# A change to a kernel

A Trainium2 kernel in raw Bass. Each change is traced through the code before it is run; then its result is given, and at the end why.

## The inputs

From the reference program:

~~~python
kernel_name = 'mk_vit_tower_postln_d1_tok_img768_r4_eac02f'
~~~

The reference program's inputs, by name, type and shape:

~~~text
x: float32 [16, 96, 96, 3]
L0_tok_W: float32 [768, 192]
L0_tok_b: float32 [192]
L0_attn_w_qkv: float32 [2304, 192]
L0_attn_w_out: float32 [192, 768]
L0_attn_b_out: float32 [192]
L0_attn_scale: float32 [12]
L0_ffn_Wr: float32 [192, 8]
L0_ffn_br: float32 [8]
L0_ffn_Wgu: float32 [8, 192, 384]
L0_ffn_bgu: float32 [8, 384]
L0_ffn_Wd: float32 [8, 192, 192]
L0_ffn_bd: float32 [8, 192]
~~~

## The kernel

This version passes the check below. Parts that the changes do not touch are left out, as marked.

~~~python
import math
import concourse.bass as bass
from concourse import mybir
from contextlib import ExitStack
D = 192
DA, DB = 128, 64
PD, NC = 768, 6
B, SEQ = 16, 36
T = B * SEQ
TH = T // 2
H, DH = 12, 64
NP = H // 2
E, FI = 8, 192
NPAIR = E // 2
NT = 3 * NPAIR
IMG = 3
GRP = IMG * SEQ
SIZES = [GRP] * (B // IMG) + [SEQ * (B % IMG)] * (B % IMG > 0)
OFFS = [GRP * g for g in range(len(SIZES))]
NG = len(SIZES)
NU = 2 * NG
TSIZES = [GRP, GRP, GRP, 124, 128]
TOFFS = [0, GRP, 2 * GRP, 3 * GRP, 3 * GRP + 124]
NTT = len(TSIZES)
LATE = 3
BANK = 512
HB = 3
LN_EPS, NORM_EPS = 1e-5, 1e-8
ALPHA, LIMIT = 1.702, 7.0
GLU_LIMIT = LIMIT / (1.0 + math.exp(-ALPHA * LIMIT))
MASKED = -2.0 ** 126
C_TOKB, C_BOUT, C_SCALE, C_BR, C_BGU, C_IOTA, C_WR, C_BD = 0, 2, 4, 10, 18, 42, 50, 66
C_SMALL = C_BD + D
TD = 96
LAST_LO = 2 * NT - 2
NACT = 6
XW = T + 2 * 128
STG = 6
STGW = 768
def vit_layer(nc, xw_in, w_qkv_a, w_qkv_b, w_out, w_gu_a, w_gu_b, w_down, small, out):
    f32, f32r, bf16, u32 = mybir.dt.float32, mybir.dt.float32r, mybir.dt.bfloat16, mybir.dt.uint32
    ALU = mybir.AluOpType
    ACT = mybir.ActivationFunctionType
    X = mybir.AxisListType.X
    ctx = ExitStack()
    with ctx:
        def sb(name, shape, dt=f32):
            return ctx.enter_context(nc.sbuf_tensor(name, shape, dt))
        def sem(name):
            return ctx.enter_context(nc.semaphore(name))
        def f(ap):
            return ap.bitcast(f32)
# ... lines 53 to 63 left out
        V = reg_x[:, 0:NG * PD].rearrange("p (g n) -> p g n", g=NG)
# ... lines 65 to 76 left out
        PT = reg_p[:, 12 * GRP:24 * GRP].rearrange("p (k n) -> p k n", k=2)
        Pr2 = sb("Pr2", [128, 6 * GRP])
        wout = sb("wout", [128, NP, D])
        sm = sb("sm", [128, C_SMALL])
# ... lines 81 to 120 left out
        lg = sb("lg", [128, 8])
# ... lines 122 to 127 left out
        ps = ctx.enter_context(nc.psum_tensor("ps", [128, 8, BANK], f32))
        def halves(bank):
            return ps[:, bank:bank + 2, 0:TH]
        def two(ap):
            return ap.rearrange("p (a n) -> p a n", a=2)
        def probabilities(u):
            return (Pr[:, 0], Pr[:, 1], Pr2)[u % 3]
        def o_tiles(g):
            if g < LATE:
                return oT[:, g % 2, :, 0:SIZES[g]]
            o = OFFS[g] - OFFS[LATE]
            return qk[:, NP:2 * NP, o:o + SIZES[g]]
        def o_stationary(i, m):
            if i < LATE:
                return oT[:, i % 2, m, 0:TSIZES[i]]
            o = TOFFS[i] - TOFFS[LATE]
            return qk[:, NP + m, o:o + TSIZES[i]]
        W_BATCH = [(0, 1, 2), (3, 4)]
# ... lines 146 to 148 left out
        (s_filler, s_fill, s_sel, s_const, s_smprep, s_smhi, s_xhi, s_xlo, s_whi, s_wlod, s_wlop, s_tok, s_hthi, s_htlo, s_hb,
# ... lines 150 to 154 left out
         s_zst, s_zmv, s_zve, s_zrstd, s_znb, s_res) = [
            sem(n) for n in (
                "s_filler s_fill s_sel s_const s_smprep s_smhi s_xhi s_xlo s_whi s_wlod s_wlop s_tok s_hthi s_htlo s_hb "
                "s_qk s_sq s_raw s_ssq s_ssk s_fold s_root s_eps0 s_rec0 s_r0 s_nln s_r s_v s_vev s_qn s_kn0 s_kn "
                "s_s s_mx s_sub s_e s_sum s_rinv s_p s_pt s_ptev s_pv s_oev s_op "
                "s_st s_mv s_ve s_rstd s_h1 s_ht s_h1hi s_h1lo s_lgm s_lg s_top s_gap s_ti s_idx s_egap "
                "s_rs s_p1 s_far s_p2 s_w2 s_wt s_w2hi s_w2lo "
                "s_gm s_um s_bm s_glu s_u s_b s_act s_ahi s_alo s_alod s_dn s_z s_zd s_zt s_zs "
# ... lines 163 to 167 left out
        P_GU = [(6, 7), (8, 9), (11, 12), (14, 15)]
        P_WD = [10, 13, 16]
# ... lines 170 to 174 left out
        def raw_piece(k):
            return stage[:, k % STG, :]
        def arrival(k):
            return s_piece[k], 16 * len(pieces[k])
        def gu_place(s):
            return (s + 3) % NPAIR
        def piece_dst(k):
            if k < 6:
                return wqkv[:, k // 2, k % 2]
            s = [i for i in range(NPAIR) if k in P_GU[i]][0]
            return wgu[:, gu_place(s), P_GU[s].index(k)]
        def lo_done(k):
            return (s_wlod, k + 1) if k < 2 else (s_wlop, w_count(k))
        def w_count(k):
            return k - 1 + sum(1 for i in P_WD if i <= k)
        uses = [("qk", m) for m in range(10)] + [("sum", 0), ("qk", 10), ("qk", 11), ("v", 0), ("v", 1), ("sum", 1)]
        uses += [("v", g) for g in range(2, NG)]
        slot = {use: 2 * (n % 4) for n, use in enumerate(uses)}
        def slot_read(use):
            n = uses.index(use)
            if n < 4:
                return None
            kind, j = uses[n - 4]
            return {"qk": s_raw, "sum": s_root, "v": s_vev}[kind], j + 1
        def s_bank(u):
            return 2 * (u % 2)
        O_BANK = 6
        L_BANK, HT_COL, LG_COL = 7, 0, 500
        ACC = 4
        B_BANK = O_BANK
        def ht_bank(g):
            return O_BANK if g < 2 else L_BANK
        def wt_bank(b):
            return (O_BANK, L_BANK)[b]
        def place(n):
            return n if n < Z0_AT else n + 1
        Z0_AT = NT + 4
        def e_bank(n):
            return 2 * (place(n) % 2)
        def z_bank(a):
            return 2 * ((Z0_AT if a == 0 else 2 * NT + 1) % 2)
        block = ctx.enter_context(nc.Block())
        @block.sync
        def _(sp):
            for c in range(NC):
                sp.dma_start(xs[:, c], xw_in[c]).then_inc(s_x[c], 16)
                if c == 0:
                    sp.dma_start(sm[:, :], small).then_inc(s_small, 16)
            for k in range(len(pieces)):
                if k >= STG:
# ... lines 225 to 234 left out
        def _(pool):
# ... lines 236 to 240 left out
            def fill(ap, base, pattern, value, n):
                pool.wait_ge(s_sel, n)
                nc.gpsimd.affine_select(out=ap, in_=ap, compare_op=ALU.not_equal, fill=value, base=base,
                                        pattern=pattern, channel_multiplier=1).then_inc(s_sel, 1)
# ... lines 245 to 254 left out
            for i, row in enumerate((0, E, 32, 32 + E)):
                fill(onehot3, -row, [[-1, E], [0, 128]], 1.0, 7 + i)
            def w_lo(k):
                pool.wait_ge(*arrival(k))
                pool.wait_ge(s_whi, k + 1)
                raw = raw_piece(k)
                if k in P_WD:
                    c = 4 * P_WD.index(k)
                    raw = raw.rearrange("p (c n) -> p c n", c=4)
                    nc.gpsimd.tensor_tensor(wd[:, c:c + 4, 256:384], raw[:, :, 0:DA], f(wd[:, c:c + 4, 0:DA]),
                                            ALU.subtract).then_inc(s_wlop, 1)
                    nc.gpsimd.tensor_tensor(wd[:, c:c + 4, 192:256], raw[:, :, DA:D], f(wd[:, c:c + 4, 128:192]),
                                            ALU.subtract).then_inc(s_wlop, 1)
                else:
                    dst = piece_dst(k)
                    if k >= 8:
                        pool.wait_ge(s_v, NG)
                    nc.gpsimd.tensor_tensor(dst[:, 1, :], raw, f(dst[:, 0, :]), ALU.subtract).then_inc(s_wlop, 1)
            def add_square(m):
                pool.wait_ge(s_sq, m + 1)
                if m > 7:
                    pool.wait_ge(s_ssk, m - 7)
                nc.gpsimd.tensor_tensor(ss[:, 1], ss[:, 1], sq[:, m % 3], ALU.add).then_inc(s_ssk, 1)
# ... lines 278 to 281 left out
            def k_norm(g):
                n, o = SIZES[g], OFFS[g]
                kk = qk[:, NP:2 * NP, o:o + n]
                if g == 1:
                    pool.wait_ge(s_r, 2)
                    pool.wait_ge(s_raw, 12)
                nc.gpsimd.tensor_tensor(kk, kk, rnorm[:, 1:2, o:o + n].to_broadcast([128, NP, n]),
                                        ALU.mult).then_inc(s_kn, 1)
            def probs(u):
                n = SIZES[u // 2]
                pool.wait_ge(s_rinv, u + 1)
                pp = probabilities(u)[0:n, 0:6 * n].rearrange("p (h j) -> p h j", h=6)
                nc.gpsimd.tensor_tensor(pp, pp, rinv[0:n, u % 2, :].unsqueeze(2).to_broadcast([n, 6, n]),
                                        ALU.mult).then_inc(s_p, 1)
            def root(g, n, ve, done):
                pool.wait_ge(ve, g + 1)
                nc.gpsimd.tensor_tensor(rstd[0:n, :], var_e[0:n, :], half[0:n, :], ALU.pow).then_inc(done, 1)
            def gap_exp(g):
                n = TSIZES[g]
                pool.wait_ge(s_gap, g + 1)
                nc.gpsimd.tensor_tensor(rt[0:n, 3:4], euler[0:n, :], rt[0:n, 2:3], ALU.pow).then_inc(s_egap, 1)
            def z_root(a):
                pool.wait_ge(s_zve, a + 1)
                nc.gpsimd.tensor_tensor(zrstd[0:TD, a, :], zvar[0:TD, a, :], half[0:TD, :].to_broadcast([TD, 3]),
                                        ALU.pow).then_inc(s_zrstd, 1)
            def act_lo(n):
                pool.wait_ge(s_ahi, n + 1)
                nc.gpsimd.tensor_tensor(acts[:, n % NACT, 1], act_f[:, n % 4], f(acts[:, n % NACT, 0]),
                                        ALU.subtract).then_inc(s_alo, 1)
            pool.wait_ge(s_qn, 1)
            w_lo(6)
            pool.wait_ge(s_kn0, 1)
            w_lo(7)
            k_norm(1)
            for k in range(0, NU):
                if k in (5, 7, 9):
                    root(k // 2 - 2, TSIZES[k // 2 - 2], s_ve, s_rstd)
                probs(k)
                if k in (0, 2, 4, 6):
                    k_norm(2 + k // 2)
                if k >= 7 and k % 2 == 1:
                    gap_exp(k // 2 - 3)
                if k in (1, 3, 5):
                    w_lo(8 + k // 2)
                if k >= 7:
                    w_lo(k + 4)
            root(3, TSIZES[3], s_ve, s_rstd)
            w_lo(16)
            act_lo(0)
            act_lo(1)
            act_lo(2)
            root(4, TSIZES[4], s_ve, s_rstd)
            act_lo(3)
            act_lo(4)
            act_lo(5)
            gap_exp(3)
            act_lo(6)
            gap_exp(4)
            for n in range(7, LAST_LO):
                act_lo(n)
                if n == NT + 8:
                    z_root(0)
            z_root(1)
        @block.scalar
        def _(act):
            def x_hi(c):
                act.wait_ge(s_x[c], 16)
                nc.scalar.activation(xw[:, c, 0, :], xs[:, c, :], ACT.Copy).then_inc(s_xhi, 1)
            def w_hi(k):
                act.wait_ge(*arrival(k))
                raw = raw_piece(k)
                if k in P_WD:
                    c = 4 * P_WD.index(k)
                    dst = wd[:, c:c + 4, 0:D]
                    raw = raw.rearrange("p (c n) -> p c n", c=4)
                else:
                    dst = piece_dst(k)[:, 0, :]
                    if k >= 8:
                        act.wait_ge(s_v, NG)
                nc.scalar.activation(dst, raw, ACT.Copy).then_inc(s_whi, 1)
            act.wait_ge(s_small, 16)
            nc.scalar.activation(small_hi[:, :], sm[:, C_WR:C_SMALL], ACT.Copy).then_inc(s_smhi, 1)
            for c in range(1, NC):
                x_hi(c)
            w_hi(0)
            w_hi(1)
            for t in range(2):
                act.wait_ge(s_tok, t + 1)
                nc.scalar.activation(two(hT[:, t]), halves(4 + 2 * t), ACT.Identity,
                                     bias=sm[:, C_TOKB + t:C_TOKB + t + 1]).then_inc(s_hthi, 1)
            def h_bias(t):
                act.wait_ge(s_htlo, t + 1)
                act.wait_ge(s_smprep, 4)
                nc.scalar.activation(two(hb[:, t]), halves(4 + 2 * t), ACT.Identity,
                                     bias=tbo[:, t:t + 1]).then_inc(s_hb, 1)
            h_bias(0)
            h_bias(1)
            def square(m):
                act.wait_ge(s_qk, m + 1)
                if 4 <= m % NP:
                    act.wait_ge(s_ssk if m >= NP else s_ssq, m % NP - 3)
                elif m > NP:
                    act.wait_ge(s_ssq, 5)
                dst = ss[:, m // NP] if m % NP == 0 else sq[:, m % 3]
                nc.scalar.activation(two(dst), halves(slot["qk", m]), ACT.Square).then_inc(s_sq, 1)
            def root(t):
                act.wait_ge(s_fold, t + 1)
                nc.scalar.activation(two(rnorm[:, t]), halves(slot["sum", t]), ACT.Sqrt).then_inc(s_root, 1)
            def first_root(t):
                act.wait_ge(s_rec0, t + 1)
                nc.scalar.activation(rnorm[:, t, 0:GRP], rnorm[:, t, 0:GRP], ACT.Sqrt).then_inc(s_r0, 1)
            def norm_ln(t):
                act.wait_ge(s_root, t + 1)
                nc.scalar.activation(rnorm[:, t, GRP:T], rnorm[:, t, GRP:T], ACT.Ln, bias=small_eps[:, :])\
                    .then_inc(s_nln, 1)
            def norm_exp(t):
                act.wait_ge(s_nln, t + 1)
                nc.scalar.activation(rnorm[:, t, GRP:T], rnorm[:, t, GRP:T], ACT.Exp, scale=-0.5).then_inc(s_r, 1)
            def v_evac(g):
                n = SIZES[g]
                act.wait_ge(s_v, g + 1)
                if g >= 1:
                    act.wait_ge(s_vev, g)
                nc.scalar.activation(V[0:n, g].rearrange("p (a n) -> p a n", a=2),
                                     ps[0:n, slot["v", g]:slot["v", g] + 2, 0:PD // 2], ACT.Copy).then_inc(s_vev, 1)
# ... lines 407 to 426 left out
            def exps(u):
                n = SIZES[u // 2]
                act.wait_ge(s_sub, u + 1)
                if u >= 3:
                    act.wait_ge(s_pt, u - 2)
                b = s_bank(u)
                nc.scalar.activation(probabilities(u)[0:n, 0:6 * n].rearrange("p (b n) -> p b n", b=2),
                                     ps[0:n, b:b + 2, 0:HB * n], ACT.Exp).then_inc(s_e, 1)
            def pt_evac(u):
                n = SIZES[u // 2]
                act.wait_ge(s_pt, u + 1)
                if u >= 2:
                    act.wait_ge(s_pv, u - 1)
                nc.scalar.activation(PT[0:n, u % 2, 0:6 * n].rearrange("p (b n) -> p b n", b=2),
                                     ps[0:n, 4:6, 0:HB * n], ACT.Copy).then_inc(s_ptev, 1)
            def o_evac(u):
                g, j = divmod(u, 2)
                n = SIZES[g]
                act.wait_ge(s_pv, u + 1)
                if g == 2:
                    act.wait_ge(s_op, 1)
                nc.scalar.activation(o_tiles(g)[:, 3 * j:3 * j + 3, :],
                                     ps[:, O_BANK, 0:HB * n].rearrange("p (m n) -> p m n", m=3), ACT.Copy)\
                    .then_inc(s_oev, 1)
            def h1_evac(g):
                n, o = TSIZES[g], TOFFS[g]
                act.wait_ge(s_ht, g + 1)
                nc.scalar.activation(h1T[:, 0:2, o:o + n],
                                     ps[:, ht_bank(g), HT_COL:HT_COL + 2 * n].rearrange("p (k n) -> p k n", k=2),
                                     ACT.Copy).then_inc(s_h1hi, 1)
            def choose(g):
                n = TSIZES[g]
                iota = sm[0:n, C_IOTA:C_IOTA + 8]
                act.wait_ge(s_ti, g + 1)
                if g >= 1:
                    act.wait_ge(s_w2, 2 * g)
                nc.scalar.activation(rt[0:n, 0:2], top_i[0:n, 0:2], ACT.Copy).then_inc(s_idx, 1)
                act.wait_ge(s_idx, g + 1)
                for j in range(2):
                    nc.scalar.activation(far[0:n, j, :], iota, ACT.Abs, bias=rt[0:n, j:j + 1], scale=-1.0)\
                        .then_inc(s_far, 1)
                act.wait_ge(s_p1, g + 1)
                nc.scalar.activation(p2[0:n, :], rt[0:n, 4:6], ACT.Copy, scale=rt[0:n, 3:4]).then_inc(s_p2, 1)
                act.wait_ge(s_far, 2 * g + 2)
                act.wait_ge(s_p2, g + 1)
                if g >= 3:
                    act.wait_ge(s_wt, g - 2)
                for j, prob in enumerate((rt[0:n, 4:6], p2[0:n, :])):
                    nc.scalar.activation(w2[0:n, g % 3, 0:64].rearrange("p (a e) -> p a e", a=2)[:, :, 8 * j:8 * j + 8],
                                         far[0:n, j:j + 1, :].to_broadcast([n, 2, 8]), ACT.Relu,
                                         bias=prob[:, 0:1], scale=prob[:, 1:2]).then_inc(s_w2, 1)
            def w2_hi(b):
                first, last = W_BATCH[b][0], W_BATCH[b][-1]
                o, n = TOFFS[first], TOFFS[last] + TSIZES[last] - TOFFS[first]
                act.wait_ge(s_wt, last + 1)
                nc.scalar.activation(w2T[:, o:o + n], ps[:, wt_bank(b), 0:n], ACT.Copy).then_inc(s_w2hi, 1)
            def expert(n):
                c = n % NT
                cg = C_BGU + 6 * (c // 3) + c % 3
                act.wait_ge(s_gm, n + 1)
                if n >= 4:
                    act.wait_ge(s_act, n - 3)
                nc.scalar.activation(glu[:, n % 4], ps[:, e_bank(n), 0:TH], ACT.Gelu_apprx_sigmoid,
                                     bias=sm[:, cg:cg + 1]).then_inc(s_glu, 1)
            def act_hi(n):
                act.wait_ge(s_act, n + 1)
                if n >= NACT:
                    act.wait_ge(s_dn, n - NACT + 1)
                nc.scalar.activation(acts[:, n % NACT, 0], act_f[:, n % 4], ACT.Copy).then_inc(s_ahi, 1)
            def z_scale(i):
                act.wait_ge(s_zrstd, 1)
                act.wait_ge(s_znb, 1)
                nc.scalar.activation(res[0:TD, i, :], zs[0:TD, i, :], ACT.Identity, bias=znb[0:TD, i:i + 1],
                                     scale=zrstd[0:TD, 0, i:i + 1]).then_inc(s_res, 1)
            def z_copy(a):
                act.wait_ge(s_dn, NT * (a + 1))
                if a == 1:
                    act.wait_ge(s_zt, 1)
                nc.scalar.activation(zT[:, 0], ps[:, ACC, 0:TH], ACT.Copy).then_inc(s_z, 1)
            def z_evac():
                act.wait_ge(s_zt, 1)
                nc.scalar.activation(zs[0:TD, 0:2, :], ps[0:TD, z_bank(0), 0:2 * D].rearrange("p (i n) -> p i n", i=2),
                                     ACT.Copy).then_inc(s_zs, 1)
                nc.scalar.activation(zs[0:TD, 2, :], ps[0:TD, z_bank(0) + 1, 0:D], ACT.Copy).then_inc(s_zs, 1)
            for k in range(0, NU):
                exps(k)
                if k == 10:
                    h1_evac(2)
                if k >= 3:
                    o_evac(k - 3)
                if k >= 2:
                    pt_evac(k - 2)
                if k in (6, 8):
                    h1_evac(k // 2 - 3)
                if k in (8, 11):
                    choose((k - 8) // 3)
                if k in (0, 2, 4):
                    w_hi(8 + k // 2)
                if k >= 6:
                    w_hi(k + 5)
            o_evac(9)
            pt_evac(10)
            choose(2)
            expert(0)
            o_evac(10)
            pt_evac(11)
            expert(1)
            o_evac(11)
            w2_hi(0)
            expert(2)
            expert(3)
            act_hi(0)
            h1_evac(3)
            act_hi(1)
            act_hi(2)
            expert(4)
            act_hi(3)
            expert(5)
            act_hi(4)
            h1_evac(4)
            expert(6)
            act_hi(5)
            choose(3)
            expert(7)
            act_hi(6)
            choose(4)
            expert(8)
            act_hi(7)
            for n in range(9, 2 * NT):
                expert(n)
                if n == NT + 4:
                    act_hi(n - 1)
                act_hi(n if n >= NT + 4 else n - 1)
                if n == 10:
                    w2_hi(1)
                if n == NT + 2:
                    z_copy(0)
                if n == NT + 3:
                    z_evac()
                if n == 2 * NT - 2:
                    for i in range(3):
                        z_scale(i)
            z_copy(1)
        @block.vector
        def _(dve):
            def x_lo(c):
                dve.wait_ge(s_x[c], 16)
                dve.wait_ge(s_xhi, c)
                nc.vector.tensor_tensor(xw[:, c, 1, :], xs[:, c, :], f(xw[:, c, 0, :]), ALU.subtract).then_inc(s_xlo, 1)
            def w_lo(k):
                dve.wait_ge(*arrival(k))
                dve.wait_ge(s_whi, k + 1)
                dst = piece_dst(k)
                nc.vector.tensor_tensor(dst[:, 1, :], raw_piece(k), f(dst[:, 0, :]), ALU.subtract).then_inc(s_wlod, 1)
            nc.vector.memset(small_eps[:, :], NORM_EPS)
            dve.wait_ge(s_small, 16)
            nc.vector.reciprocal(inv_scale[:, :], sm[:, C_SCALE:C_SCALE + NP]).then_inc(s_smprep, 1)
            nc.vector.tensor_scalar_add(bup1[:, :], sm[:, C_BGU:C_BGU + 2 * NT].rearrange(
                "p (s u k) -> p s u k", s=NPAIR, u=2)[:, :, 1], 1.0).then_inc(s_smprep, 1)
            nc.vector.tensor_tensor(tbo[:, :], sm[:, C_TOKB:C_TOKB + 2], sm[:, C_BOUT:C_BOUT + 2],
                                    ALU.add).then_inc(s_smprep, 1)
            dve.wait_ge(s_smhi, 1)
            nc.vector.tensor_tensor(small_lo[:, :], sm[:, C_WR:C_SMALL], f(small_hi[:, :]),
                                    ALU.subtract).then_inc(s_smprep, 1)
            for c in range(1, NC):
                x_lo(c)
            w_lo(0)
            w_lo(1)
            up = slice(64, 128)
            dve.wait_ge(s_hthi, 1)
            nc.vector.scalar_tensor_tensor(out=two(hT[:, 2]), in0=halves(4), scalar=sm[:, C_TOKB:C_TOKB + 1],
                                           in1=two(f(hT[:, 0])), op0=ALU.add, op1=ALU.subtract).then_inc(s_htlo, 1)
            dve.wait_ge(s_hthi, 2)
            nc.vector.scalar_tensor_tensor(out=two(hT[up, 1]), in0=ps[up, 6:8, 0:TH],
                                           scalar=sm[up, C_TOKB + 1:C_TOKB + 2], in1=two(f(hT[up, 1])),
                                           op0=ALU.add, op1=ALU.subtract).then_inc(s_htlo, 1)
            dve.wait_ge(s_sel, 11)
# ... lines 604 to 608 left out
            def raw(m):
                dve.wait_ge(s_sq, m + 1)
                if m < NP:
                    nc.vector.tensor_scalar(two(qk[:, m]), halves(slot["qk", m]), inv_scale[:, m:m + 1], None,
                                            ALU.mult).then_inc(s_raw, 1)
                else:
                    nc.vector.tensor_copy(two(qk[:, m]), halves(slot["qk", m])).then_inc(s_raw, 1)
            def add_square_k(m):
                dve.wait_ge(s_ssk, m - 7)
                nc.vector.tensor_tensor(ss[:, 1], ss[:, 1], sq[:, m % 3], ALU.add).then_inc(s_ssk, 1)
            def add_square(m):
                if m > 1:
                    dve.wait_ge(s_ssq, m - 1)
                nc.vector.tensor_tensor(ss[:, 0], ss[:, 0], sq[:, m % 3], ALU.add).then_inc(s_ssq, 1)
            def first_norm(t):
                dve.wait_ge(s_root, t + 1)
                nc.vector.tensor_scalar_add(rnorm[:, t, 0:GRP], rnorm[:, t, 0:GRP], NORM_EPS).then_inc(s_eps0, 1)
                dve.wait_ge(s_eps0, t + 1)
                nc.vector.reciprocal(rnorm[:, t, 0:GRP], rnorm[:, t, 0:GRP]).then_inc(s_rec0, 1)
# ... lines 628 to 637 left out
            def v_evac(g):
                n = SIZES[g]
                dve.wait_ge(s_v, g + 1)
                dve.wait_ge(s_vev, g)
                nc.vector.tensor_copy(V[0:n, g].rearrange("p (a n) -> p a n", a=2),
                                      ps[0:n, slot["v", g]:slot["v", g] + 2, 0:PD // 2]).then_inc(s_vev, 1)
            def first_k():
                kk = qk[:, NP:2 * NP, 0:GRP]
                dve.wait_ge(s_r0, 2)
                dve.wait_ge(s_raw, 12)
                nc.vector.tensor_tensor(kk, kk, rnorm[:, 1:2, 0:GRP].to_broadcast([128, NP, GRP]),
                                        ALU.mult).then_inc(s_kn0, 1)
# ... lines 650 to 682 left out
            def statistics(g, src, st_done, mv_done, ve_done):
                n = src.shape[0]
                nc.vector.bn_stats(stats[0:n, :], src).then_inc(st_done, 1)
                dve.wait_ge(st_done, g + 1)
                nc.vector.bn_aggr(mv[0:n, :], stats[0:n, :]).then_inc(mv_done, 1)
                dve.wait_ge(mv_done, g + 1)
                nc.vector.tensor_scalar_add(var_e[0:n, :], mv[0:n, 1:2], LN_EPS).then_inc(ve_done, 1)
            def ln1_stats(g):
                n = TSIZES[g]
                dve.wait_ge(s_op, g + 1)
                if g >= 1:
                    dve.wait_ge(s_h1, 2 * g)
                statistics(g, ps[0:n, L_BANK, 0:D], s_st, s_mv, s_ve)
            def ln1(g):
                n = TSIZES[g]
                dve.wait_ge(s_rstd, g + 1)
                if g >= 2:
                    dve.wait_ge(s_ht, g - 1)
                nc.vector.tensor_scalar(h1[0:n, g % 2, 0:D], ps[0:n, L_BANK, 0:D], mv[0:n, 0:1], rstd[0:n, 0:1],
                                        ALU.subtract, ALU.mult).then_inc(s_h1, 1)
                nc.vector.tensor_scalar(h1[0:n, g % 2, D:D + DB], ps[0:n, L_BANK, DA:D], mv[0:n, 0:1], rstd[0:n, 0:1],
                                        ALU.subtract, ALU.mult).then_inc(s_h1, 1)
            def h1_lo(g):
                n, o = TSIZES[g], TOFFS[g]
                dve.wait_ge(s_h1hi, g + 1)
                nc.vector.tensor_tensor(h1T[:, 2, o:o + n], ps[:, ht_bank(g), HT_COL:HT_COL + n], f(h1T[:, 0, o:o + n]),
                                        ALU.subtract).then_inc(s_h1lo, 1)
                nc.vector.tensor_tensor(h1T[up, 1, o:o + n], ps[up, ht_bank(g), HT_COL + n:HT_COL + 2 * n],
                                        f(h1T[up, 1, o:o + n]), ALU.subtract).then_inc(s_h1lo, 1)
            def read_logits(g):
                n = TSIZES[g]
                dve.wait_ge(s_lgm, g + 1)
                if g >= 1:
                    dve.wait_ge(s_ti, g)
                nc.vector.tensor_tensor(lg[0:n, :], ps[0:n, ht_bank(g), LG_COL:LG_COL + 8], sm[0:n, C_BR:C_BR + 8],
                                        ALU.add).then_inc(s_lg, 1)
            def rank(g):
                n = TSIZES[g]
                dve.wait_ge(s_lg, g + 1)
                nc.vector.max(top[0:n, :], lg[0:n, :]).then_inc(s_top, 1)
                dve.wait_ge(s_top, g + 1)
                if g >= 1:
                    dve.wait_ge(s_w2, 2 * g)
                nc.vector.tensor_scalar(rt[0:n, 2:3], top[0:n, 1:2], top[0:n, 0:1], None, ALU.subtract)\
                    .then_inc(s_gap, 1)
                nc.vector.max_index(top_i[0:n, :], top[0:n, :], lg[0:n, :]).then_inc(s_ti, 1)
            def router_weights(g):
                n = TSIZES[g]
                dve.wait_ge(s_egap, g + 1)
                nc.vector.tensor_scalar(rt[0:n, 6:7], rt[0:n, 3:4], 1.0, None, ALU.add).then_inc(s_rs, 1)
                nc.vector.tensor_scalar(rt[0:n, 7:8], rt[0:n, 3:4], -1.0, -1.0, ALU.mult, ALU.add).then_inc(s_rs, 1)
                dve.wait_ge(s_rs, 2 * g + 2)
                nc.vector.reciprocal(rt[0:n, 4:6], rt[0:n, 6:8]).then_inc(s_p1, 1)
            def w2_lo(b):
                first, last = W_BATCH[b][0], W_BATCH[b][-1]
                o, n = TOFFS[first], TOFFS[last] + TSIZES[last] - TOFFS[first]
                dve.wait_ge(s_w2hi, b + 1)
                nc.vector.tensor_tensor(w2T[32:48, o:o + n], ps[32:48, wt_bank(b), 0:n],
                                        f(w2T[32:48, o:o + n]), ALU.subtract).then_inc(s_w2lo, 1)
            def up_in(n):
                c = n % NT
                dve.wait_ge(s_um, n + 1)
                if n >= 4:
                    dve.wait_ge(s_act, n - 3)
                nc.vector.tensor_scalar(upw[:, n % 4], ps[:, e_bank(n) + 1, 0:TH], bup1[:, c:c + 1], LIMIT + 1,
                                        ALU.add, ALU.min).then_inc(s_u, 1)
            def weigh(n):
                dve.wait_ge(s_bm, n + 1)
                dve.wait_ge(s_u, n + 1)
                nc.vector.scalar_tensor_tensor(out=upw[:, n % 4], in0=upw[:, n % 4], scalar=1.0 - LIMIT,
                                               in1=ps[:, B_BANK, 0:TH], op0=ALU.max, op1=ALU.mult).then_inc(s_b, 1)
            def expert_in(n):
                up_in(n)
                weigh(n)
                expert_act(n)
            def expert_act(n):
                dve.wait_ge(s_glu, n + 1)
                dve.wait_ge(s_b, n + 1)
                if n >= 4:
                    dve.wait_ge(s_alo, min(n - 3, LAST_LO))
                nc.vector.scalar_tensor_tensor(out=act_f[:, n % 4], in0=glu[:, n % 4], scalar=GLU_LIMIT,
                                               in1=upw[:, n % 4], op0=ALU.min, op1=ALU.mult).then_inc(s_act, 1)
            def act_lo(n):
                dve.wait_ge(s_ahi, n + 1)
                nc.vector.tensor_tensor(acts[:, n % NACT, 1], act_f[:, n % 4], f(acts[:, n % NACT, 0]),
                                        ALU.subtract).then_inc(s_alod, 1)
            def z_tail(a):
                dve.wait_ge(s_dn, NT * (a + 1))
                if a == 1:
                    dve.wait_ge(s_zt, 1)
                nc.vector.tensor_copy(zT[:, 1], ps[:, ACC + 1, 0:TH]).then_inc(s_zd, 1)
            def z_tile(a, i):
                if a == 0:
                    return zs[0:TD, i, :]
                return ps[0:TD, z_bank(1) + i // 2, D * (i % 2):D * (i % 2) + D]
            def ln2_stats(a, i):
                if a == 0:
                    dve.wait_ge(s_zs, 2)
                else:
                    dve.wait_ge(s_zt, 2)
                nc.vector.bn_stats(zstats[0:TD, i, :], z_tile(a, i)).then_inc(s_zst, 1)
                dve.wait_ge(s_zst, 3 * a + i + 1)
                nc.vector.bn_aggr(zmv[0:TD, a, i, :], zstats[0:TD, i, :]).then_inc(s_zmv, 1)
            def ln2_var(a):
                dve.wait_ge(s_zmv, 3 * a + 3)
                nc.vector.tensor_scalar_add(zvar[0:TD, a, :], zmv[0:TD, a, :, 1], LN_EPS).then_inc(s_zve, 1)
            def ln2_scale(a):
                dve.wait_ge(s_zrstd, a + 1)
                dve.wait_ge(s_res, 3)
                for i in range(3):
                    nc.vector.tensor_scalar(res[0:TD, 3 * a + i, :], z_tile(a, i), zmv[0:TD, a, i, 0:1],
                                            zrstd[0:TD, a, i:i + 1], ALU.subtract, ALU.mult).then_inc(s_res, 1)
# ... lines 795 to 797 left out
            for k in range(0, NU):
# ... lines 799 to 809 left out
                if k >= 7 and k % 2 == 1:
                    read_logits(k // 2 - 3)
                    rank(k // 2 - 3)
                if k in (6, 8, 10):
                    h1_lo(k // 2 - 3)
                if k in (8, 10):
                    router_weights(k // 2 - 4)
            router_weights(2)
            up_in(0)
            ln1_stats(3)
            ln1(3)
            up_in(1)
            w2_lo(0)
            up_in(2)
            weigh(0)
            expert_act(0)
            h1_lo(3)
            up_in(3)
            weigh(1)
            expert_act(1)
            weigh(2)
            expert_act(2)
            ln1_stats(4)
            up_in(4)
            ln1(4)
            weigh(3)
            expert_act(3)
            up_in(5)
            weigh(4)
            expert_act(4)
            h1_lo(4)
            up_in(6)
            weigh(5)
            expert_act(5)
            read_logits(3)
            rank(3)
            read_logits(4)
            up_in(7)
            weigh(6)
            expert_act(6)
            router_weights(3)
            rank(4)
            up_in(8)
            weigh(7)
            expert_act(7)
            router_weights(4)
            for n in range(9, 2 * NT):
                if n == NT + 4:
                    weigh(n - 1)
                    expert_act(n - 1)
                if n < NT + 4:
                    up_in(n)
                    weigh(n - 1)
                    expert_act(n - 1)
                else:
                    expert_in(n)
                if n == 10:
                    w2_lo(1)
                if n == NT + 2:
                    z_tail(0)
                if NT + 6 <= n < NT + 9:
                    ln2_stats(0, n - NT - 6)
                if n == NT + 9:
                    ln2_var(0)
                if n == NT + 10:
                    dve.wait_ge(s_zrstd, 1)
                    nc.vector.scalar_tensor_tensor(out=znb[0:TD, :], in0=zmv[0:TD, 0, :, 0], scalar=-1.0,
                                                   in1=zrstd[0:TD, 0, :], op0=ALU.mult, op1=ALU.mult).then_inc(s_znb, 1)
            act_lo(2 * NT - 2)
            act_lo(2 * NT - 1)
            z_tail(1)
            for i in range(3):
# ... lines 882 to 885 left out
        def _(pe):
            mm = nc.tensor.matmul
            def keep_warm(n):
                for _ in range(n):
                    mm(ps[:, 3, :], filler[:, 0:128], filler, start=True, stop=True)
# ... lines 891 to 950 left out
            def norm_sum(t):
                pe.wait_ge(s_sel, 11)
                pe.wait_ge(s_ssk if t else s_ssq, 5)
                pe.wait_ge(*slot_read(("sum", t)))
                for a in range(2):
                    last = mm(ps[:, slot["sum", t] + a, 0:TH], fold[:, :], ss[:, t, TH * a:TH * a + TH],
                              start=True, stop=True)
                last.then_inc(s_fold, 1)
            def v_proj(g):
                n, o = SIZES[g], OFFS[g]
                if g == 0:
                    pe.wait_ge(*lo_done(5))
                pe.wait_ge(*slot_read(("v", g)))
                tok = slice(o, o + n)
                for a in range(2):
                    cols = slice(PD // 2 * a, PD // 2 * (a + 1))
                    out_ap = ps[0:n, slot["v", g] + a, 0:PD // 2]
                    mm(out_ap, hT[:, 0, tok], wqkv[:, 2, 0, 0, cols], start=True, stop=False)
                    mm(out_ap, hT[:, 0, tok], wqkv[:, 2, 0, 1, cols], start=False, stop=False)
                    mm(out_ap, hT[:, 2, tok], wqkv[:, 2, 0, 0, cols], start=False, stop=False)
                    mm(out_ap, hT[:, 1, tok], wqkv[:, 2, 1, 0, cols], start=False, stop=False)
                    last = mm(out_ap, hT[:, 1, tok], wqkv[:, 2, 1, 1, cols], start=False, stop=True)
                last.then_inc(s_v, 1)
# ... lines 974 to 1020 left out
            def p_transpose(u):
                n = SIZES[u // 2]
                if u == 0:
                    pe.wait_ge(s_vev, NG - 1)
                else:
                    pe.wait_ge(s_ptev, u)
                pe.wait_ge(s_p, u + 1)
                for i in range(2):
                    for m in range(3):
                        last = nc.tensor.transpose(ps[0:n, 4 + i, m * n:(m + 1) * n],
                                                   probabilities(u)[0:n, (3 * i + m) * n:(3 * i + m + 1) * n], ident[0:n, 0:n])
                last.then_inc(s_pt, 1)
            def weighted(u):
                g, j = divmod(u, 2)
                n = SIZES[g]
                pe.wait_ge(s_ptev, u + 1)
                if u == 0:
                    pe.wait_ge(s_vev, NG)
                else:
                    pe.wait_ge(s_oev, u)
                if u in (4, 6):
                    pe.wait_ge(s_h1lo, u - 2)
                if u in (5, 7):
                    pe.wait_ge(s_lg, (u - 3) // 2)
                for m in range(3):
                    for i in range(2):
                        c = 128 * (3 * j + m) + 64 * i
                        last = mm(ps[64 * i:64 * i + 64, O_BANK, m * n:(m + 1) * n], V[0:n, g, c:c + 64],
                                  PT[0:n, u % 2, (3 * i + m) * n:(3 * i + m + 1) * n], start=True, stop=True)
                last.then_inc(s_pv, 1)
            def project(g):
                n, o = TSIZES[g], TOFFS[g]
                pe.wait_ge(s_oev, (2, 4, 6, 10, 12)[g])
                if g == 0:
                    pe.wait_ge(s_wo, 16)
                    pe.wait_ge(s_hb, 2)
                else:
                    pe.wait_ge(s_h1, 2 * g)
                if g == 3:
                    pe.wait_ge(s_lg, 3)
                if g == 4:
                    pe.wait_ge(s_h1lo, 8)
                tok = slice(o, o + n)
                for m in range(NP):
                    mm(ps[0:n, L_BANK, 0:D], o_stationary(g, m), wout[:, m, :], start=(m == 0), stop=False,
                       skip_group_check=True)
                mm(ps[0:n, L_BANK, 0:DA], hb[:, 0, tok], ident[:, :], start=False, stop=False, skip_group_check=True)
                mm(ps[0:n, L_BANK, DA:D], hb[:, 1, tok], ident[:, 0:DB], start=False, stop=True,
                   skip_group_check=True).then_inc(s_op, 1)
            def h1_transpose(g):
                n = TSIZES[g]
                if g < 2:
                    pe.wait_ge(s_oev, 2 * g + 4)
                pe.wait_ge(s_h1, 2 * g + 2)
                nc.tensor.transpose(ps[:, ht_bank(g), HT_COL:HT_COL + n], h1[0:n, g % 2, 0:DA], ident[0:n, 0:n])
                nc.tensor.transpose(ps[:, ht_bank(g), HT_COL + n:HT_COL + 2 * n], h1[0:n, g % 2, DA:D + DB],
                                    ident[0:n, 0:n]).then_inc(s_ht, 1)
            def logits(g):
                n, o = TSIZES[g], TOFFS[g]
                tok = slice(o, o + n)
                pe.wait_ge(s_h1lo, 2 * (g + 1) if g < LATE else 2 * NTT)
                if g < 2:
                    pe.wait_ge(s_oev, 2 * g + 5)
                else:
                    pe.wait_ge(s_lg, g)
                out_ap = ps[0:n, ht_bank(g), LG_COL:LG_COL + 8]
                a_hi, a_lo, b_hi, b_lo = small_hi[:, 0:8], small_lo[:, 0:8], small_hi[:, 8:16], small_lo[:, 8:16]
                mm(out_ap, h1T[:, 0, tok], a_hi, start=True, stop=False, skip_group_check=True)
                mm(out_ap, h1T[:, 0, tok], a_lo, start=False, stop=False, skip_group_check=True)
                mm(out_ap, h1T[:, 2, tok], a_hi, start=False, stop=False, skip_group_check=True)
                mm(out_ap, h1T[:, 1, tok], b_hi, start=False, stop=False, skip_group_check=True)
                mm(out_ap, h1T[:, 1, tok], b_lo, start=False, stop=True, skip_group_check=True).then_inc(s_lgm, 1)
            def w_transpose(b):
                if b == 0:
                    pe.wait_ge(s_oev, NU)
                else:
                    pe.wait_ge(s_lg, NTT)
                for g in W_BATCH[b]:
                    n, c = TSIZES[g], TOFFS[g] - TOFFS[W_BATCH[b][0]]
                    pe.wait_ge(s_w2, 2 * g + 2)
                    nc.tensor.transpose(ps[:, wt_bank(b), c:c + n], w2[0:n, g % 3, :], ident[0:n, 0:n])\
                        .then_inc(s_wt, 1)
            def gate_up(n):
                a, c = divmod(n, NT)
                s, k = divmod(c, 3)
                b = e_bank(n)
                if n == 0:
                    pe.wait_ge(s_e, NU)
                    pe.wait_ge(s_h1lo, 6)
                if n == NT:
                    pe.wait_ge(s_h1lo, 2 * NTT)
                if a == 0 and k == 0:
                    pe.wait_ge(*lo_done(P_GU[s][1]))
                back = [q for q in range(2 * NT) if place(q) == place(n) - 2]
                if place(n) - 2 == Z0_AT:
                    pe.wait_ge(s_zs, 2)
                for u in range(2):
                    if back:
                        pe.wait_ge((s_glu, s_u)[u], back[0] + 1)
                    part = slice(384 * u + 128 * k, 384 * u + 128 * k + 128)
                    last = wide(b + u, lambda j: wgu[:, gu_place(s), 0, j, part],
                                lambda j: wgu[:, gu_place(s), 1, j, part], h1T, a)
                    last.then_inc((s_gm, s_um)[u], 1)
            def spread(n):
                a, c = divmod(n, NT)
                s, k = divmod(c, 3)
                if n == 0:
                    pe.wait_ge(s_oev, NU)
                    pe.wait_ge(s_w2lo, 1)
                else:
                    pe.wait_ge(s_b, n)
                if n == NT:
                    pe.wait_ge(s_w2lo, 2)
                first = 256 * s + (0, 128, 64)[k]
                mm(ps[:, B_BANK, 0:TH], onehot[:, first:first + 128], w2T[:, TH * a:TH * a + TH], start=True, stop=True)\
                    .then_inc(s_bm, 1)
            def expert(n):
                gate_up(n)
                spread(n)
            def residual(a):
                if a == 0:
                    pe.wait_ge(s_ptev, NU)
                    pe.wait_ge(s_w2lo, 1)
                else:
                    pe.wait_ge(s_w2lo, 2)
                    pe.wait_ge(s_z, 1)
                    pe.wait_ge(s_zd, 1)
                cols = slice(TH * a, TH * a + TH)
                mm(ps[:, ACC, 0:TH], ident_r[:, :], h1T[:, 0, cols], start=True, stop=False, skip_group_check=True)
                mm(ps[:, ACC, 0:TH], ident_r[:, :], h1T[:, 2, cols], start=False, stop=False, skip_group_check=True)
                mm(ps[:, ACC + 1, 0:TH], ident_r[:, :], h1T[:, 1, cols], start=True, stop=False, skip_group_check=True)
                for part in (bd_hi, bd_lo):
                    mm(ps[:, ACC, 0:TH], part[:, 0:DA], w2T[:, cols], start=False, stop=False, skip_group_check=True)
                    mm(ps[0:64, ACC + 1, 0:TH], part[:, DA:D], w2T[:, cols], start=False, stop=False,
                       skip_group_check=True)
            def down(n):
                a, c = divmod(n, NT)
                if a == 0 and c % 4 == 0:
                    pe.wait_ge(*lo_done(P_WD[c // 4]))
                pe.wait_ge(*((s_alo, n + 1) if n < LAST_LO else (s_alod, n + 1 - LAST_LO)))
                hi, lo = acts[:, n % NACT, 0], acts[:, n % NACT, 1]
                end = c == NT - 1
                mm(ps[:, ACC, 0:TH], wd[:, c, 0:DA], hi, start=False, stop=False, skip_group_check=True)
                mm(ps[:, ACC, 0:TH], wd[:, c, 256:384], hi, start=False, stop=False, skip_group_check=True)
                mm(ps[:, ACC, 0:TH], wd[:, c, 0:DA], lo, start=False, stop=end, skip_group_check=True)
                mm(ps[:, ACC + 1, 0:TH], wd[:, c, 128:256], hi, start=False, stop=False, skip_group_check=True)
                mm(ps[0:64, ACC + 1, 0:TH], wd[:, c, 128:192], lo, start=False, stop=end, skip_group_check=True)\
                    .then_inc(s_dn, 1)
            def z_tiles(a):
# ... lines 1170 to 1172 left out
                if a == 0:
                    pe.wait_ge(s_glu, Z0_AT - 1)
                    pe.wait_ge(s_u, Z0_AT - 1)
                else:
                    pe.wait_ge(s_glu, 2 * NT)
                    pe.wait_ge(s_u, 2 * NT)
                for i in range(3):
                    o = D * (i % 2)
                    tok = slice(TD * i, TD * i + TD)
                    nc.tensor.transpose(ps[0:TD, b + i // 2, o:o + DA], zT[:, 0, tok], ident[:, :])
                    last = mm(ps[0:TD, b + i // 2, o + DA:o + D], zT[:, 1, tok], fold[:, 0:DB], start=True, stop=True)
                last.then_inc(s_zt, 1)
            scores(0)
            v_proj(4)
            for k in range(0, NU):
                subtract_max(k)
                if k + 1 < NU:
                    scores(k + 1)
                if k == 0:
                    v_proj(5)
                if k == 10:
                    h1_transpose(2)
                if k == 11:
                    logits(2)
                if k >= 3:
                    weighted(k - 3)
                if k >= 2:
                    p_transpose(k - 2)
                if k in (6, 8):
                    h1_transpose(k // 2 - 3)
                if k in (4, 6, 8):
                    project(k // 2 - 2)
                if k in (7, 9):
                    logits(k // 2 - 3)
            weighted(9)
            p_transpose(10)
            gate_up(0)
            project(3)
            weighted(10)
            p_transpose(11)
            gate_up(1)
            weighted(11)
            gate_up(2)
            w_transpose(0)
            spread(0)
            gate_up(3)
            spread(1)
            h1_transpose(3)
            residual(0)
            spread(2)
            project(4)
            gate_up(4)
            spread(3)
            down(0)
            gate_up(5)
            spread(4)
            down(1)
            h1_transpose(4)
            gate_up(6)
            spread(5)
            down(2)
            logits(3)
            logits(4)
            gate_up(7)
            spread(6)
            down(3)
            gate_up(8)
            spread(7)
            down(4)
            gate_up(9)
            spread(8)
            down(5)
            down(6)
            for n in range(10, 2 * NT):
                if n == NT + 4:
                    residual(1)
                    spread(n - 1)
                    z_tiles(0)
                gate_up(n)
                spread(n - 1 if n < NT + 4 else n)
                if n == 10:
                    w_transpose(1)
                if n < NT + 3:
                    down(n - 3)
                elif n > NT + 3:
                    down(n - 4)
            for n in range(2 * NT - 4, 2 * NT):
                down(n)
            z_tiles(1)
def kernel(x, L0_tok_W, L0_tok_b, L0_attn_w_qkv, L0_attn_w_out, L0_attn_b_out, L0_attn_scale, L0_ffn_Wr, L0_ffn_br,
# ... lines 1263 to 1266 left out
    def arr(a):
        return np.asarray(a)
# ... lines 1269 to 1274 left out
    def tiles(a):
        lead = a.shape[0]
        a = a.reshape(lead, NPAIR, 2, 2, FI)
        full = a[..., :DA].transpose(0, 1, 3, 2, 4).reshape(lead, NPAIR, 2, 2 * DA)
        rest = a[..., DA:].transpose(0, 1, 3, 2, 4).reshape(lead, NPAIR, 2, 2 * DB)
        return np.concatenate([full, rest], axis=3).reshape(lead, NPAIR, 6 * 128)
# ... lines 1281 to 1301 left out
    for name, a in ins.items():
        arrays[name] = np.ascontiguousarray(a)
        aps.append(nc.dram_tensor(name, a.shape, mybir.dt.float32, kind="ExternalInput").ap())
    out = nc.dram_tensor("out", (T, D), mybir.dt.float32, kind="ExternalOutput").ap()
# ... lines 1306 to 1309 left out
~~~

## The check

Each version is built for the chip and then run in the instruction-level simulator with its race detector on. The run must end, and the outputs must be finite and agree with the reference within bounds. A version can fail by a data race, a semaphore race, a deadlock, NaN or inf, wrong values, a read of memory that it has not written, or a refusal by the build. The simulator fills memory that was never written with NaN and refuses most reads of bytes that still belong to an earlier tile.

## Change 1, to the kernel above

~~~diff
--- before.py
+++ after.py
@@ -199,9 +199,11 @@
         def s_bank(u):
             return 2 * (u % 2)
         O_BANK = 6
-        L_BANK, HT_COL, LG_COL = 7, 0, 500
+        L_BANK, HT_COL, LG_COL = 7, 0, 480
         ACC = 4
         B_BANK = O_BANK
+        def lg_col(g):
+            return LG_COL + 8 * (g == NTT - 1)
         def ht_bank(g):
             return O_BANK if g < 2 else L_BANK
         def wt_bank(b):
@@ -323,19 +325,20 @@
                     gap_exp(k // 2 - 3)
                 if k in (1, 3, 5):
                     w_lo(8 + k // 2)
-                if k >= 7:
+                if 7 <= k < 11:
                     w_lo(k + 4)
             root(3, TSIZES[3], s_ve, s_rstd)
+            w_lo(15)
+            act_lo(0)
             w_lo(16)
-            act_lo(0)
             act_lo(1)
             act_lo(2)
             root(4, TSIZES[4], s_ve, s_rstd)
             act_lo(3)
             act_lo(4)
             act_lo(5)
+            act_lo(6)
             gap_exp(3)
-            act_lo(6)
             gap_exp(4)
             for n in range(7, LAST_LO):
                 act_lo(n)
@@ -522,34 +525,35 @@
                     choose((k - 8) // 3)
                 if k in (0, 2, 4):
                     w_hi(8 + k // 2)
-                if k >= 6:
+                if 6 <= k < 10:
                     w_hi(k + 5)
             o_evac(9)
             pt_evac(10)
             choose(2)
             expert(0)
+            w_hi(15)
             o_evac(10)
             pt_evac(11)
             expert(1)
             o_evac(11)
             w2_hi(0)
+            w_hi(16)
             expert(2)
-            expert(3)
             act_hi(0)
             h1_evac(3)
+            expert(3)
             act_hi(1)
             act_hi(2)
             expert(4)
             act_hi(3)
             expert(5)
+            h1_evac(4)
             act_hi(4)
-            h1_evac(4)
             expert(6)
             act_hi(5)
-            choose(3)
             expert(7)
             act_hi(6)
-            choose(4)
+            choose(3)
             expert(8)
             act_hi(7)
             for n in range(9, 2 * NT):
@@ -557,6 +561,8 @@
                 if n == NT + 4:
                     act_hi(n - 1)
                 act_hi(n if n >= NT + 4 else n - 1)
+                if n == 9:
+                    choose(4)
                 if n == 10:
                     w2_hi(1)
                 if n == NT + 2:
@@ -711,10 +717,10 @@
                                         f(h1T[up, 1, o:o + n]), ALU.subtract).then_inc(s_h1lo, 1)
             def read_logits(g):
                 n = TSIZES[g]
-                dve.wait_ge(s_lgm, g + 1)
+                dve.wait_ge(s_lgm, g + 1 if g < LATE else NTT)
                 if g >= 1:
                     dve.wait_ge(s_ti, g)
-                nc.vector.tensor_tensor(lg[0:n, :], ps[0:n, ht_bank(g), LG_COL:LG_COL + 8], sm[0:n, C_BR:C_BR + 8],
+                nc.vector.tensor_tensor(lg[0:n, :], ps[0:n, ht_bank(g), lg_col(g):lg_col(g) + 8], sm[0:n, C_BR:C_BR + 8],
                                         ALU.add).then_inc(s_lg, 1)
             def rank(g):
                 n = TSIZES[g]
@@ -824,9 +830,9 @@
             weigh(0)
             expert_act(0)
             h1_lo(3)
-            up_in(3)
             weigh(1)
             expert_act(1)
+            up_in(3)
             weigh(2)
             expert_act(2)
             ln1_stats(4)
@@ -841,18 +847,17 @@
             up_in(6)
             weigh(5)
             expert_act(5)
+            up_in(7)
+            weigh(6)
+            expert_act(6)
             read_logits(3)
             rank(3)
             read_logits(4)
-            up_in(7)
-            weigh(6)
-            expert_act(6)
-            router_weights(3)
-            rank(4)
             up_in(8)
             weigh(7)
             expert_act(7)
-            router_weights(4)
+            router_weights(3)
+            rank(4)
             for n in range(9, 2 * NT):
                 if n == NT + 4:
                     weigh(n - 1)
@@ -863,6 +868,8 @@
                     expert_act(n - 1)
                 else:
                     expert_in(n)
+                if n == 9:
+                    router_weights(4)
                 if n == 10:
                     w2_lo(1)
                 if n == NT + 2:
@@ -1081,9 +1088,7 @@
                 pe.wait_ge(s_h1lo, 2 * (g + 1) if g < LATE else 2 * NTT)
                 if g < 2:
                     pe.wait_ge(s_oev, 2 * g + 5)
-                else:
-                    pe.wait_ge(s_lg, g)
-                out_ap = ps[0:n, ht_bank(g), LG_COL:LG_COL + 8]
+                out_ap = ps[0:n, ht_bank(g), lg_col(g):lg_col(g) + 8]
                 a_hi, a_lo, b_hi, b_lo = small_hi[:, 0:8], small_lo[:, 0:8], small_hi[:, 8:16], small_lo[:, 8:16]
                 mm(out_ap, h1T[:, 0, tok], a_hi, start=True, stop=False, skip_group_check=True)
                 mm(out_ap, h1T[:, 0, tok], a_lo, start=False, stop=False, skip_group_check=True)
@@ -1192,10 +1197,10 @@
                     v_proj(5)
                 if k == 10:
                     h1_transpose(2)
+                if k >= 3:
+                    weighted(k - 3)
                 if k == 11:
                     logits(2)
-                if k >= 3:
-                    weighted(k - 3)
                 if k >= 2:
                     p_transpose(k - 2)
                 if k in (6, 8):
@@ -1212,30 +1217,30 @@
             p_transpose(11)
             gate_up(1)
             weighted(11)
+            w_transpose(0)
             gate_up(2)
-            w_transpose(0)
             spread(0)
-            gate_up(3)
-            spread(1)
             h1_transpose(3)
             residual(0)
+            spread(1)
+            gate_up(3)
+            project(4)
             spread(2)
-            project(4)
+            down(0)
             gate_up(4)
             spread(3)
-            down(0)
+            down(1)
             gate_up(5)
             spread(4)
-            down(1)
+            down(2)
             h1_transpose(4)
             gate_up(6)
             spread(5)
-            down(2)
+            down(3)
+            gate_up(7)
+            spread(6)
             logits(3)
             logits(4)
-            gate_up(7)
-            spread(6)
-            down(3)
             gate_up(8)
             spread(7)
             down(4)
~~~

### Trace

1. Hunks in order.
- `LG_COL` goes 500→480, and new `lg_col(g)` gives 488 for g = 4, else 480 (PSUM banks 6 and 7).
- Pool: `w_lo(15)` leaves the loop and follows `root(3)`, `act_lo(0)` precedes `w_lo(16)`, and `act_lo(6)` precedes `gap_exp(3)`.
- Scalar: `w_hi(15)` comes after `expert(0)` and `w_hi(16)` after `w2_hi(0)`. `expert(3)`, `h1_evac(4)`, `choose(3)` and `choose(4)` move.
- Vector: `read_logits` waits `s_lgm` >= 5 for g >= 3. `up_in(3)`, the 3/4 router work and `router_weights(4)` move.
- PE: `logits` loses its `s_lg` wait, `logits(2)` follows `weighted(8)`, and `w_transpose(0)`, `gate_up(3)`, the `down`s and `logits(3)`, `logits(4)` move.

2. Constants: SIZES = 5×108 + 36, so NG = 6, NU = 12, NTT = 5, NT = 12, LATE = 3, LAST_LO = 22, and W_BATCH = (0,1,2),(3,4).

3. Do the logit columns overlap anything? `h1_transpose` covers at most 2·128 = 256 columns, `weighted` 3·108 = 324, `project` 192, `w_transpose` at most 324 and `spread` 288. Columns 480:488 and 488:496 lie above all of these and below 512. `lg_col` is used by both writer and reader, and both compute the same value.

4. Does `logits(4)` spoil `logits(3)`? Both are in bank 7, and `start=True` of g = 4 clears has_written bits there. The PSUM page of the Trainium skill says only bits are cleared, not data. `logits(3)` has issued its last accumulate before that, and TensorE writes land in issue order, so columns 480:488 keep their sums.

5. Does the removed `pe.wait_ge(s_lg, g)` open a bank collision? Each g is taken separately.
- g = 2: it writes bank 7, while logits 0 and 1 are in bank 6. Bank 7 was last read by `h1_evac(2)` and `h1_lo(2)`, closed by `s_h1lo` >= 6. `weighted(7)` earlier on PE also waited `s_lg` >= 2.
- g = 3: the read of logits 2 is closed by `project(3)`, `if g == 3: pe.wait_ge(s_lg, 3)`. The reads of h1 tiles are closed by `s_h1lo` >= 10.
- g = 4: could Vector read logits 3 while PE writes logits 4? `dve.wait_ge(s_lgm, g + 1 if g < LATE else NTT)` makes it wait for 5, which is the last matmul of `logits(4)`. The next PE write to bank 7 is `w_transpose(1)`, which waits `s_lg` >= 5. No collision on bank 7.

6. `logits(2)` after `weighted(8)`: the latter waits `s_ptev` >= 9 and `s_oev` >= 8, given by Scalar at k = 10 (`pt_evac(8)`, `o_evac(7)`). `h1_lo(2)` is Vector k = 10. Neither depends on `logits(2)`, so nothing circles here.

7. Weights. Pool order of pieces stays 2..16. `w_count(15)` = 14 + 2 = 16 and `w_count(16)` = 15 + 3 = 18, matching the increments. `w_hi(15)` on Scalar needs the piece's arrival. The SP wait lines are left out; the staging slots are 15%6 = 3 and 16%6 = 4, last used by pieces 9 and 10, whose `w_lo` are at Pool k = 3 and 5. Pool `w_lo(15)` waits `s_whi` >= 16, after `expert(0)`. That needs `gate_up(0)` (`s_e` >= 12, piece 7) and `choose(2)`, whose `gap_exp(2)` is at Pool k = 11, before `w_lo(15)`. No cycle.

8. Can `act_lo(0)` before `w_lo(16)` stall? `act_hi(0)` follows `w_hi(16)` on Scalar, and `down(8)` is the first consumer of piece 16. Piece 15 is first needed by `gate_up(9)`. Both are far ahead of use. The aliasing declarations (53 to 76) are partly left out; the printed waits for those places are kept.

9. PE from `weighted(11)`. `w_transpose(0)` waits `s_oev` >= 12 and `s_w2` up to 6. `choose(2)` precedes `expert(0)`, and `o_evac(11)` needs `weighted(11)` and, ahead of it on Scalar, `expert(1)`, which `gate_up(1)` feeds. Scalar `w2_hi(0)` waits `s_wt` >= 3, then `expert(2)` waits for `gate_up(2)`, next on PE. `spread(0)` waits `s_w2lo` >= 1, from Vector after `ln1(3)` and `up_in(1)`. That closes bank 6 reuse as well.

10. `h1_transpose(3)` waits `s_h1` >= 8. `spread(1)` waits `s_b` >= 1: Vector has done `up_in(2)` and `weigh(0)`. Vector then meets `h1_lo(3)`, which wants `h1_evac(3)`; Scalar does it after `act_hi(0)`, before `expert(3)`. This matters because `gate_up(3)` and `expert(3)` come later, and no wait points forward. `weigh(1)` has spread 1, and `up_in(3)` then follows `gate_up(3)`. `project(4)` waits `s_h1lo` >= 8, given by `h1_lo(3)`.

11. Middle trips. `spread(2)` needs `s_b` 2, and `down(0)` needs `s_alo` 1. `gate_up(4)` needs `s_glu`, `s_u` 3. `ln1_stats(4)` follows `expert_act(2)` with `s_op` 5 supplied. `ln1(4)` needs Pool `root(4)`, behind `act_lo(2)`, which needs `act_hi(2)` from `expert_act(2)`. `h1_transpose(4)` comes after `down(2)`, which needs `act_lo(2)`. `h1_evac(4)` follows `expert(5)`, whose `gate_up(5)` is earlier on PE, and `h1_lo(4)` comes before `up_in(6)`. `spread(5)` wants only `weigh(4)`. These all proceed.

12. Is there a cycle round the late router? Vector does `expert_act(6)` (`s_alo` >= 3, `s_glu` >= 7), then waits `s_lgm` 5. PE reaches the logits after `spread(6)`, with `s_b` >= 6 from `weigh(5)`. `rank(3)` raises `s_gap` 4. Pool passes `act_lo(6)` once `act_hi(6)` runs, and that precedes `choose(3)` on Scalar, so `gap_exp(3)` is reached. `expert_act(7)` needs `expert(7)`, before `choose(3)`. `router_weights(3)` gives `s_p1` 4, `choose(3)` gives `s_w2` 8, `rank(4)` proceeds, and `gap_exp(4)` follows.

13. While Pool sits at `gap_exp(4)`, `s_alo` stands at 7. `down(5)` and `down(6)` need 6 and 7, which explains the moved `act_lo(6)`. `expert_act(8)` needs 5. `choose(4)` needs `router_weights(4)`, after `expert_act(8)`, which needs `expert(8)`, issued before it on Scalar. `w_transpose(1)` at n = 10 waits `s_w2` 10 ahead of `down(7)`. Scalar needs only `expert(9)` and `act_hi(8)` before `choose(4)`, and `gate_up(9)` is done. `w2_hi(1)` then sees `s_wt` 5. The chain runs through; `gate_up(10)` needs `s_glu` 9, `expert(8)`.

14. Shared router buffers: `read_logits(4)` overwrites `lg` after `s_ti` >= 4. `rt[:, 2:3]` and `top_i` for g = 4 wait `s_w2` >= 8, after every read by `choose(3)`. `rt[:, 3:4]` follows `s_gap` 5, so `router_weights(3)` has read it through `s_p1`. `w2` slots wait on `s_wt`. `upw` and `act_f` keep their `s_act` and `s_alo` waits.

15. Remaining banks: experts use 0 to 3, and `p_transpose(11)` finishes in 4 and 5 before `residual(0)` by `s_ptev` >= 12. From n = 11 the loops are unchanged.

16. No fault remains in the printed lines. The riskiest access is `logits(4)` writing bank 7 with no `s_lg` wait, and the `NTT` wait in `read_logits` closes it. The forecast is a pass, with some doubt for the unseen buffer aliases.

Verdict before the run: it passes the check (chance of passing: 89 in 100).

### Result

The version passed the check.

## Why change 1 passed

A near version deadlocked:

~~~text
DeadlockException: Deadlock detected!
simulate(): machine quiescent with 52 timeline(s) still parked — deadlock:
  core 0 I-1186: parked on SemWait { wait: SyncWait { sync_type: semaphore, id: 196, ant_name: Some("s_glu"), wait_mode: sem_ge_imm, wait_value: Some(10), wait_reg: None }, receive_overhead_ns: 11 }
  core 0 I-2359: parked on SemWait { wait: SyncWait { sync_type: semaphore, id: 189, ant_name: Some("s_w2"), wait_mode: sem_ge_imm, wait_value: Some(10), wait_reg: None }, receive_overhead_ns: 29 }
~~~

From that version to this one:

~~~diff
--- before.py
+++ after.py
@@ -557,5 +557,4 @@
             expert(8)
             act_hi(7)
-            choose(4)
             for n in range(9, 2 * NT):
                 expert(n)
@@ -563,4 +562,6 @@
                     act_hi(n - 1)
                 act_hi(n if n >= NT + 4 else n - 1)
+                if n == 9:
+                    choose(4)
                 if n == 10:
                     w2_hi(1)
@@ -868,4 +869,6 @@
                 else:
                     expert_in(n)
+                if n == 9:
+                    router_weights(4)
                 if n == 10:
                     w2_lo(1)
~~~

The easiest break is the late router of group 4. Scalar's `choose(4)` executes `act.wait_ge(s_p1, g + 1)`, so it needs `s_p1` >= 5, and only the fifth `router_weights` call provides it. Here `if n == 9: router_weights(4)` follows `expert_act(8)` on Vector, whose input `expert(8)` stands before `choose(4)` on Scalar. Nothing circles.

The near version lacks that call: the diff adds `router_weights(4)` and removes no other one. `s_p1` therefore stops at 4. Its `choose(4)` stood ahead of `expert(9)`, so Scalar likely parks at `s_p1` >= 5 (that wait is not among the printed lines of the message).

The two printed waits follow. `s_glu` >= 10 is likely Vector's `expert_act(9)`, since `expert(9)` is queued behind `choose(4)`. `s_w2` >= 10 matches `w_transpose(1)` at g = 4, on PE after `gate_up(10)` and `spread(9)`; `choose(3)` left `s_w2` at 8.

The rule comes from the code: a threshold must be reached by increments on a path that does not wait on it. Moving `choose(4)` later without adding the call would still hang at `s_p1` (not run). The earlier passing kernel had `router_weights(4)` before the loop.

On a chip. No chip run of this version is shown, and a pass in the simulator leaves that open.

The trace in hindsight. The forecast was right. Step 13 decided it: it named `router_weights(4)` as the producer for `choose(4)` and placed `expert(8)` ahead of both. Step 12 closed the same chain for group 3.

One aside in step 13 is false: the count of 7 at `gap_exp(4)` "explains the moved act_lo(6)". The old order ran `act_lo(6)` between `gap_exp(3)` and `gap_exp(4)`, so `s_alo` was already 7 at `gap_exp(4)` before the change.

Steps 7 and 8 leaned on left-out SP waits and buffer declarations. The pass settles both doubts for the simulator, as it does bank 7 without the `s_lg` wait in step 5.

To carry over. When a producer call and its consumer are moved into a later loop on different engines, count that each producer still runs once per group, and that nothing it needs is queued behind the consumer's wait.
